# A change to a kernel

A Trainium2 kernel in raw Bass. Each change is traced through the code before it is run; then its result is given, and at the end why.

## The kernel

This version passes the check below. Parts that the changes do not touch are left out, as marked.

~~~python
from contextlib import ExitStack
import numpy as np
import concourse.bass as bass
from concourse import mybir
F32 = mybir.dt.float32
F32R = mybir.dt.float32r
I32 = mybir.dt.int32
ACT = mybir.ActivationFunctionType
ALU = mybir.AluOpType
P = 128
D = 128
TABLES = 26
VECS = TABLES + 1
LOOKUPS = 10
LOOK_ROWS = 1000
LOOK_K = 125
LOOK_CH = LOOK_ROWS // LOOK_K
UNIT_CH = LOOK_CH // 2
LOAD_K = LOOK_K // 16 * 16
RAWS = 4
SLOTS = 5
TURN_UNIT = SLOTS - 1
GATHERS = TABLES - LOOKUPS
ROWS = GATHERS
ROW = 28
HALF = ROW // 2
FOLD = HALF - 1
QUAD = 32
Y_PARTS = P // QUAD
PAIRS = VECS * (VECS - 1) // 2
CHUNKS = 3
CHUNK = PAIRS // CHUNKS
GROUP = 4
GROUPS = GATHERS // GROUP
HALF_GATHERS = GATHERS // 2
HALF_GROUPS = HALF_GATHERS // GROUP
DUOS = LOOKUPS // 2
DUO_BANK = (2, 0, 1, 0, 1)
DUO_BACK = (5, 3, 3, 2, 2)
EARLY = 4
PARTS = 4
GRAM_PARTS = tuple(QUAD * n // PARTS for n in range(PARTS + 1))
H1, H2 = 512, 256
def pair_rows(fields):
    vector = [0] + [1 + f for f in fields]
    rows = []
    for i in range(FOLD):
        for p in range(VECS):
            a, b = (p, i + HALF) if p < i + HALF else (i, p - FOLD)
            a, b = sorted((vector[a], vector[b]))
            rows.append(a * VECS - a * (a + 1) // 2 + b - a - 1)
    return np.array(rows)
def build(nc, dense_rows, ids, look_ids, tables, look_tables, w1_dense, w1_pairs, b1, w2, b2, w3,
          fold_mask, identity, row_numbers, out):
    batch = dense_rows.shape[1]
    tiles = batch // P
    pairs = tiles // 2
    assert tiles % 2 == 0 and pairs >= 3 and len(tables) == GATHERS and GROUPS == 4
    PAIR = 2 * P
    with ExitStack() as ctx:
        def sb(name, shape, dt=F32):
            return ctx.enter_context(nc.sbuf_tensor(name, shape, dt))
        def psum(name, shape):
            return ctx.enter_context(nc.psum_tensor(name, shape, F32))
        def sem(name):
            return ctx.enter_context(nc.semaphore(name))
        ids_sb = sb("ids_sb", [P, tiles, GATHERS], I32)
        vecs = [sb(f"vecs{j}", [P, ROWS, D]) for j in range(2)]
        vecs_both = sb("vecs_T", [D, 2, P, ROW])
        vecs_T = [vecs_both[:, j, :, :] for j in range(2)]
        raw = [sb(f"raw{k}", [P, LOOK_CH * D]) for k in range(RAWS)]
# ... lines 72 to 74 left out
        STEP_IDS = LOOKUPS // 2
        step_ids = [sb(f"step_ids{a}", [P, STEP_IDS, PAIR], I32) for a in range(2)]
        onehot = sb("onehot", [LOOK_K, SLOTS, UNIT_CH, PAIR], F32R)
        looked = sb("looked", [D, LOOKUPS, PAIR])
        row_no = sb("row_no", [P, LOOK_CH])
        gram_rows = sb("gram_rows", [P, 2, FOLD, QUAD])
        pair_rows_sb = sb("pair_rows_sb", [P, PAIRS])
        block_ip = pair_rows_sb[:, :].rearrange("p (i m) -> p i m", i=FOLD)
        dense_new = sb("dense_new", [D, PAIR])
        dense_T = sb("dense_T", [D, PAIR])
        pairs_T = sb("pairs_T", [P, CHUNKS, PAIR])
        h1_T = raw[3][:, 0:H1 // P * PAIR].rearrange("p (c b) -> p c b", c=H1 // P)
        h2_T = raw[0][:, 0:H2 // P * PAIR].rearrange("p (c b) -> p c b", c=H2 // P)
        y_rows = raw[1][:, 0:PAIR // Y_PARTS]
        w1_sb = sb("w1_sb", [P, 1 + CHUNKS, H1])
        w2_sb = sb("w2_sb", [P, H1 // P, H2])
        b2_sb = sb("b2_sb", [P, H2 // P])
        w3_sb = sb("w3_sb", [P, H2 // P, QUAD])
        ident = sb("ident", [P, P])
        mask = sb("mask", [P, FOLD, FOLD], I32)
        look_odd = psum("look_odd", [D, 512])
        vec_act = [psum(f"vec_act{j}", [P, GROUP, P]) for j in range(2)]
        gram = psum("gram", [P, QUAD, QUAD])
        small = psum("small", [P, 512])
        hid1 = psum("hid1", [P, 2, PAIR])
        look_bank = psum("look_ps", [D, 512])
        hid1_bank = hid1[:, :, :].rearrange("p o b -> p (o b)")
        look_ps = [look_bank[:, :], look_odd[:, :], hid1_bank]
        pairs_ps = small[:, 0:CHUNKS * P].rearrange("p (c b) -> p c b", c=CHUNKS)
        hid2 = hid1
        y_ps = small[:, 0:PAIR // Y_PARTS]
        pairs_end = look_bank[:, 0:CHUNKS * P].rearrange("p (c b) -> p c b", c=CHUNKS)
        gram_banks = gram[:, :, :].rearrange("p g n -> p (g n)")
        vec_banks = [bank[:, :, :].rearrange("p v b -> p (v b)") for bank in vec_act]
        hid1_end = [look_bank[:, 0:PAIR], gram_banks[:, 0:PAIR], gram_banks[:, 512:512 + PAIR], vec_banks[0][:, 0:PAIR]]
        hid2_end = [small[:, 0:PAIR], vec_banks[1][:, 0:PAIR]]
        y_ends = [hid1[:, 0, 0:PAIR // Y_PARTS], look_odd[:, 0:PAIR // Y_PARTS]]
        def raw_table(f):
            return raw[f % RAWS][0:LOOK_K, :].rearrange("p (c d) -> p c d", c=LOOK_CH)
        w1_dense_raw = raw[LOOKUPS % RAWS][:, 0:2 * H1].rearrange("p (c n) -> p c n", c=2)
        ids_in = sem("ids_in")
        dense_new_in, dense_in = sem("dense_new_in"), sem("dense_in")
# ... lines 117 to 120 left out
        table_high, table_split = sem("table_high"), sem("table_split")
# ... lines 122 to 125 left out
        ident_in, weights_in, mask_in, row_no_in = sem("ident_in"), sem("weights_in"), sem("mask_in"), sem("row_no_in")
        dve_set, w1d_summed = sem("dve_set"), sem("w1d_summed")
        turned, copied = sem("turned"), sem("copied")
        dense_placed = sem("dense_placed")
        gram_ready, gram_turned = sem("gram_ready"), sem("gram_turned")
        half_turned, half_copied, folded = sem("half_turned"), sem("half_copied"), sem("folded")
        pairs_ready, pairs_copied = sem("pairs_ready"), sem("pairs_copied")
        h1_ready, h1_copied = sem("h1_ready"), sem("h1_copied")
        h2_ready, h2_copied = sem("h2_ready"), sem("h2_copied")
        y_ready, y_copied, y_out = sem("y_ready"), sem("y_copied"), sem("y_out")
        def at(n):
            return bass.ds(n * P, P)
        def positive(n):
            return not isinstance(n, int) or n > 0
        FIRST_TURN, SECOND_TURN = 4, 4
        def q_bank(j, q):
            return q % 2
        def units(a):
            return [(i, (a * LOOKUPS + i) // 2, (a * LOOKUPS + i) % 2) for i in range(LOOKUPS)]
        with nc.Block() as block:
            @block.sync
            def _(sp):
                def load_dense_new(pair):
                    if positive(pair):
                        sp.wait_ge(dense_placed, 2 * pair)
                    sp.dma_start(dense_new[:, :], dense_rows[:, bass.ds(pair * PAIR, PAIR)]).then_inc(dense_new_in, 16)
                def load_dense(pair):
                    if positive(pair):
                        sp.wait_ge(h1_ready, 2 * pair)
                    sp.dma_start(dense_T[:, :], dense_rows[:, bass.ds(pair * PAIR, PAIR)]).then_inc(dense_in, 16)
                def load_step(s, a, pair, tables=slice(0, STEP_IDS), loaded=None):
                    if positive(s - 1):
                        sp.wait_ge(onehot_made, LOOKUPS * (s - 1))
                    count = (tables.stop - tables.start) * PAIR
                    src = look_ids[a, bass.ds(pair * STEP_IDS * PAIR + tables.start * PAIR, count)]
                    sp.dma_start(step_ids[a][:, tables, :].rearrange("p f b -> p (f b)"),
                                 src.unsqueeze(0).broadcast_to([P, count])).then_inc(loaded or step_ids_in[a], 16)
                def load_table(f):
                    if f >= RAWS:
                        sp.wait_ge(table_split, f - RAWS + 1)
                    src = look_tables[f].rearrange("(p c) d -> p c d", c=LOOK_CH)
                    for rows in (slice(0, LOAD_K), slice(LOAD_K, LOOK_K)):
                        sp.dma_start(raw_table(f)[rows], src[rows]).then_inc(table_in[f], 16)
                def load_weight(dst, src):
                    sp.dma_start(dst, src).then_inc(weights_in, 16)
                sp.dma_start(ids_sb[:, :, :], ids).then_inc(ids_in, 16)
                sp.dma_start(row_no[:, :], row_numbers).then_inc(row_no_in, 16)
                load_step(0, 0, 0, slice(0, 1), first_ids_in)
                load_table(0)
                load_step(0, 0, 0, slice(1, STEP_IDS))
                load_table(1)
                sp.dma_start(ident[:, :], identity).then_inc(ident_in, 16)
                load_dense_new(0)
                load_table(2)
                load_step(1, 1, 0)
                load_table(3)
                for f in range(4, LOOKUPS):
                    load_table(f)
                load_dense(0)
                load_step(2, 0, 1)
                sp.dma_start(mask[:, :, :].rearrange("p i q -> p (i q)"), fold_mask).then_inc(mask_in, 16)
                load_weight(b2_sb[:, :], b2)
                load_weight(w3_sb[:, :, :].rearrange("p c n -> p (c n)"), w3)
                load_weight(w1_sb[0:CHUNK, 1:3, :], w1_pairs[0:2 * CHUNK, :].rearrange("(c k) n -> k c n", k=CHUNK))
                load_weight(w1_sb[0:CHUNK, 3, :], w1_pairs[2 * CHUNK:3 * CHUNK, :])
                load_weight(w1_sb[CHUNK:CHUNK + 1, 3, :], b1)
                load_weight(w2_sb[:, :, :], w2.rearrange("(c k) n -> k c n", k=P))
                sp.wait_ge(table_split, LOOKUPS - RAWS + 1)
                sp.dma_start(w1_dense_raw, w1_dense.rearrange("(c k) n -> k c n", k=D)).then_inc(w1_dense_in, 16)
                load_step(3, 1, 1)
                load_dense_new(1)
                with sp.Fori(2, pairs) as r:
                    load_step(2 * r, 0, r)
                    load_step(2 * r + 1, 1, r)
                    load_dense(r - 1)
                    load_dense_new(r)
                load_dense(pairs - 1)
                sp.wait_ge(y_out, 16 * (pairs + 1))
            @block.gpsimd
            def _(pool):
                def gather(t):
                    j = t % 2
                    if t >= 2:
                        pool.wait_ge(turned, GROUPS * (t - 1))
                    for k in range(GATHERS):
                        nc.gpsimd.indirect_dma_start(
                            out=vecs[j][:, k, :], out_offset=None, in_=tables[k],
                            in_offset=bass.IndirectOffsetOnAxis(ap=ids_sb[:, t, k:k + 1], axis=0),
                        ).then_inc(gathered[j][k // HALF_GATHERS], 16)
                pool.wait_ge(ids_in, 16)
                for t in range(tiles):
                    gather(t)
            @block.tensor
            def _(pe):
                def turn_group(t, j, q):
                    n = GROUPS * t + q
                    if positive(n - 1):
                        pe.wait_ge(copied, n - 1)
                    for v in range(GROUP):
                        last = nc.tensor.transpose(vec_act[q_bank(j, q)][:, v, :], vecs[j][:, q * GROUP + v, :],
                                                   ident[:, :])
                    last.then_inc(turned, 1)
                def rows_in(j, pair, half):
                    pe.wait_ge(gathered[j][half], 16 * HALF_GATHERS * (pair + 1))
                def turn_half(t, j, pair, half):
                    rows_in(j, pair, half)
                    for q in range(HALF_GROUPS) if half == 0 else range(HALF_GROUPS, GROUPS):
                        turn_group(t, j, q)
                def look_up(s, a, pair, i):
# ... lines 235 to 237 left out
                    if isinstance(pair, int) and pair == 0 and half == 0:
                        pe.wait_ge(table_split, f + 1)
                    pe.wait_ge(onehot_made, LOOKUPS * s + i + 1)
                    if half == 0 and f % 2 == 0 and positive(DUOS * pair + duo + 1 - DUO_BACK[duo]):
                        pe.wait_ge(looked_up, DUOS * pair + duo + 1 - DUO_BACK[duo])
# ... lines 243 to 250 left out
                    last.then_inc(onehot_used, 1)
                def pairs_out(t, j, pair, bank=pairs_ps):
                    pe.wait_ge(folded, t + 1)
                    if positive(t):
                        pe.wait_ge(pairs_copied, t)
                    if j == 0 and positive(pair - 1):
                        pe.wait_ge(y_copied, pair)
                    for c in range(CHUNKS):
                        last = nc.tensor.transpose(
                            bank[0:CHUNK, c, :],
                            pair_rows_sb[:, c * CHUNK:(c + 1) * CHUNK], ident[:, :])
                    last.then_inc(pairs_ready, 1)
                def layer1_operands(o):
                    cols = slice(o * P, (o + 1) * P)
                    operands = [(w1_sb[:, 0, cols], dense_T[:, :])]
                    for c in range(CHUNKS):
                        k = CHUNK + (c == CHUNKS - 1)
                        operands.append((w1_sb[0:k, 1 + c, cols], pairs_T[0:k, c, :]))
                    return operands
                def layer2_operand(o, c):
                    return w2_sb[:, c, o * P:(o + 1) * P], h1_T[:, c, :]
                def layer1(m, half, look=True):
                    if half == 0:
                        pe.wait_ge(pairs_copied, 2 * m + 2)
                        pe.wait_ge(dense_in, 16 * (m + 1))
                        if positive(m):
                            pe.wait_ge(h2_copied, m + 1)
                        if look:
                            pe.wait_ge(looked_up, DUOS * (m + 2) + 1)
                    if half == 1:
                        pe.wait_ge(h1_copied, 2 * m + 1)
                    for o in range(2):
                        for c, operand in enumerate(layer1_operands(2 * half + o)):
                            last = nc.tensor.matmul(hid1[:, o, :], *operand, start=c == 0, stop=c == CHUNKS)
                    last.then_inc(h1_ready, 1)
                def layer2(m, *halves):
                    for o in halves or range(H2 // P):
                        if o == 0:
                            pe.wait_ge(h1_copied, 2 * m + 2)
                        for c in range(H1 // P):
                            last = nc.tensor.matmul(hid2[:, o, :], *layer2_operand(o, c),
                                                    start=c == 0, stop=c == H1 // P - 1)
                        if o == H2 // P - 1:
                            last.then_inc(h2_ready, 1)
                def layer3_parts(bank):
                    for c in range(H2 // P):
                        for g in range(Y_PARTS):
                            last = nc.tensor.matmul(bank[g * QUAD:(g + 1) * QUAD, :], w3_sb[:, c, :],
                                                    h2_T[:, c, g * PAIR // Y_PARTS:(g + 1) * PAIR // Y_PARTS],
                                                    start=c == 0, stop=c == H2 // P - 1)
                    return last
                def layer3(m, bank=y_ps):
                    pe.wait_ge(h2_copied, m + 2)
                    if bank is y_ps:
                        pe.wait_ge(pairs_copied, 2 * m + 3)
                    layer3_parts(bank).then_inc(y_ready, 1)
                def gram_part(j, part):
                    for g in range(GRAM_PARTS[part], GRAM_PARTS[part + 1]):
                        for s in range(P // QUAD):
                            v = vecs_T[j][:, s * QUAD + g, :]
                            last = nc.tensor.matmul(
                                gram[s * QUAD:s * QUAD + VECS, g, 0:2 * FOLD], v[:, 0:VECS],
                                v.rearrange("d (h n) -> d h n", h=2)[:, :, 0:FOLD], start=True, stop=True)
                    return last
                def wait_for_vecs(t, j, pair):
                    pe.wait_ge(copied, GROUPS * (t + 1))
                    pe.wait_ge(dense_placed, t + 1)
                    if j == 0:
                        pe.wait_ge(looked_up, DUOS * (pair + 1))
                        if positive(pair):
                            pe.wait_ge(early_merged, pair)
                    elif positive(pair):
                        pe.wait_ge(late_merged, 2 * pair)
                    if positive(t):
                        pe.wait_ge(gram_turned, t)
                def gram_first(t, j, pair):
                    wait_for_vecs(t, j, pair)
                    gram_part(j, 0)
                    gram_part(j, 1)
                def gram_second(j):
                    gram_part(j, 2)
                    gram_part(j, 3).then_inc(gram_ready, 1)
                def tile(t, j, pair, first=False, mlp=True):
                    n, k, ahead = t + 1, 1 - j, pair + j
                    def unit(i):
                        look_up(t + 2, j, pair + 1, i)
                    if mlp and j == 1:
                        layer1(pair - 1, 1)
                    rows_in(k, ahead, 0)
                    unit(0)
                    turn_group(n, k, 0)
                    unit(1)
                    turn_group(n, k, 1)
                    if not first:
                        pairs_out(t - 1, j, pair)
                    unit(2)
                    unit(3)
                    unit(4)
                    if not mlp:
                        gram_first(t, j, pair)
                    if mlp and j == 1:
                        layer2(pair - 1)
                    unit(5)
                    rows_in(k, ahead, 1)
                    turn_group(n, k, 2)
                    unit(6)
                    turn_group(n, k, 3)
                    unit(7)
                    if mlp and j == 0:
                        layer1(pair - 1, 0)
                    unit(8)
                    if mlp:
                        gram_first(t, j, pair)
                        gram_second(j)
                    if mlp and j == 1:
                        layer3(pair - 1)
                    unit(9)
                    if not mlp:
                        gram_second(j)
                pe.wait_ge(dve_set, 3)
                for i in range(LOOKUPS):
                    if i == FIRST_TURN:
                        pe.wait_ge(ident_in, 16)
# ... lines 374 to 387 left out
                gram_first(last - 1, 0, pairs - 1)
                pairs_out(last - 2, 0, pairs - 1)
                layer1(pairs - 2, 0, look=False)
                gram_second(0)
                turn_half(last, 1, pairs - 1, 0)
                turn_half(last, 1, pairs - 1, 1)
                layer1(pairs - 2, 1)
                gram_first(last, 1, pairs - 1)
                pairs_out(last - 1, 1, pairs - 1, bank=pairs_end)
                layer2(pairs - 2, 0)
                gram_second(1)
                layer2(pairs - 2, 1)
                pe.wait_ge(dense_in, 16 * pairs)
                pe.wait_ge(pairs_copied, last)
                end_ops = [layer1_operands(o) for o in range(H1 // P)]
                for o in (0, 3):
                    nc.tensor.matmul(hid1_end[o], *end_ops[o][0], start=True, stop=False)
                pe.wait_ge(gram_turned, tiles)
                for o in (1, 2):
                    nc.tensor.matmul(hid1_end[o], *end_ops[o][0], start=True, stop=False)
                layer3(pairs - 2, y_ends[0])
                pairs_out(last, 1, pairs)
                pe.wait_ge(pairs_copied, tiles)
                for o in range(H1 // P):
                    for c in range(1, 1 + CHUNKS):
# ... lines 413 to 422 left out
                layer3_parts(y_ends[1]).then_inc(y_ready, 1)
            def copy_group(engine_copy, bank, j, q):
                lo = 1 + q * GROUP
                return engine_copy(vecs_T[j][:, :, lo:lo + GROUP], bank[:, :, :].rearrange("d v b -> d b v"))
            @block.vector
            def _(dve):
                def turn(t):
                    dve.wait_ge(gram_ready, t + 1)
                    nc.vector.transpose(gram_rows[:, :, :, :].rearrange("p h n m -> p (h n m)"),
                                        gram[:, :, 0:2 * FOLD].rearrange("p g n -> p n g")).then_inc(gram_turned, 1)
                    dve.wait_ge(gram_turned, t + 1)
                    if positive(t):
                        dve.wait_ge(pairs_ready, t)
                    nc.vector.tensor_copy(block_ip, gram_rows[:, 1, :, 0:VECS]).then_inc(half_copied, 1)
                    dve.wait_ge(half_copied, t + 1)
                    dve.sem_inc(fold_begun, 1)
                    nc.vector.copy_predicated(block_ip[:, :, HALF:VECS], mask[:, :, :],
                                              gram_rows[:, 0, :, 1:HALF]).then_inc(folded, 1)
                def make_unit(s, a, i, f, half):
                    if positive(LOOKUPS * s + i + 1 - SLOTS):
                        dve.wait_ge(onehot_used, LOOKUPS * s + i + 1 - SLOTS)
                    for c in range(UNIT_CH):
                        ch = half * UNIT_CH + c
                        last = nc.vector.tensor_scalar(
                            onehot[:, i % SLOTS, c, :], step_ids[a][0:LOOK_K, f - a * LOOKUPS // 2, :],
                            row_no[0:LOOK_K, ch:ch + 1], None, ALU.is_equal)
                    last.then_inc(onehot_made, 1)
                def take_low(f):
                    dve.wait_ge(table_high, f + 1)
                    nc.vector.tensor_tensor(look_lo[:, f, :, :], raw_table(f), look_hi[:, f, :, :].bitcast(F32),
                                            ALU.subtract).then_inc(table_split, 1)
                def tile(t, j, pair, first=False, look=True):
                    made = units(j)
                    def unit(i):
                        if look:
                            make_unit(t + 2, j, *made[i])
                    if look:
                        dve.wait_ge(step_ids_in[j], 16 * (pair + 2))
                    for i in range(TURN_UNIT):
                        unit(i)
                    if not first:
                        turn(t - 1)
                    for i in range(TURN_UNIT, LOOKUPS):
                        unit(i)
                nc.vector.memset(gram[:, 0:16, :], 0.0).then_inc(dve_set, 1)
                nc.vector.memset(gram[:, 16:32, :], 0.0).then_inc(dve_set, 1)
                nc.vector.memset(pairs_T[96:P, CHUNKS - 1, :], 1.0).then_inc(dve_set, 1)
                dve.wait_ge(row_no_in, 16)
                dve.wait_ge(first_ids_in, 16)
                for s in range(2):
                    for i, f, half in units(s):
                        if i == 2 * (1 - s):
                            dve.wait_ge(step_ids_in[s], 16)
                        make_unit(s, s, i, f, half)
                        if half == 1:
                            take_low(f)
                tile(0, 0, 0, first=True)
                dve.wait_ge(mask_in, 16)
                tile(1, 1, 0)
                dve.wait_ge(w1_dense_in, 16)
                nc.vector.tensor_tensor(w1_sb[:, 0, :], w1_dense_raw[:, 0, :], w1_dense_raw[:, 1, :],
                                        ALU.add).then_inc(w1d_summed, 1)
                with dve.Fori(1, pairs - 1) as r:
                    tile(2 * r, 0, r)
                    tile(2 * r + 1, 1, r)
                last = tiles - 1
                turn(last - 2)
                dve.wait_ge(folded, last - 1)
                turn(last - 1)
                def turn_half(h):
                    return nc.vector.transpose(gram_rows[:, h, :, :].rearrange("p n m -> p (n m)"),
                                               gram[:, :, h * FOLD:(h + 1) * FOLD].rearrange("p g n -> p n g"))
                dve.wait_ge(gram_ready, tiles)
                dve.wait_ge(folded, last)
                turn_half(1).then_inc(half_turned, 1)
                turn_half(0).then_inc(gram_turned, 1)
                dve.wait_ge(gram_turned, tiles)
                dve.wait_ge(half_copied, tiles)
                dve.sem_inc(fold_begun, 1)
                nc.vector.copy_predicated(block_ip[:, :, HALF:VECS], mask[:, :, :],
                                          gram_rows[:, 0, :, 1:HALF]).then_inc(folded, 1)
            @block.scalar
            def _(act):
                def copy(t, j, q):
                    act.wait_ge(turned, GROUPS * t + q + 1)
                    copy_group(nc.scalar.copy, vec_act[q_bank(j, q)], j, q).then_inc(copied, 1)
                def place_dense(t, j, pair):
                    act.wait_ge(dense_new_in, 16 * (pair + 1))
                    nc.scalar.copy(vecs_T[j][:, :, 0], dense_new[:, j * P:(j + 1) * P]).then_inc(dense_placed, 1)
                def copy_pairs(t, j, bank=pairs_ps):
                    act.wait_ge(pairs_ready, t + 1)
                    nc.scalar.copy(pairs_T[0:CHUNK, :, j * P:(j + 1) * P], bank[0:CHUNK, :, :]).then_inc(pairs_copied, 1)
                def relu1(m, half):
                    act.wait_ge(h1_ready, 2 * m + half + 1)
                    nc.scalar.activation(h1_T[:, 2 * half:2 * half + 2, :], hid1[:, :, :], ACT.Relu).then_inc(h1_copied, 1)
                def relu2(m):
                    act.wait_ge(h2_ready, m + 1)
                    nc.scalar.activation(h2_T[:, 0, :], hid2[:, 0, :], ACT.Relu, bias=b2_sb[:, 0:1])
                    nc.scalar.activation(h2_T[:, 1, :], hid2[:, 1, :], ACT.Relu,
                                         bias=b2_sb[:, 1:2]).then_inc(h2_copied, 1)
                def result(m, bank=y_ps):
                    act.wait_ge(y_ready, m + 1)
                    act.wait_ge(y_out, 16 * (m + 1))
                    nc.scalar.copy(y_rows, bank).then_inc(y_copied, 1)
                    act.wait_ge(y_copied, m + 2)
                    act.dma_start(out[bass.ds(m * Y_PARTS, Y_PARTS), :], y_rows[0:P:QUAD, :]).then_inc(y_out, 16)
                def take_looked(s, a, pair, i):
                    _, f, half = units(a)[i]
# ... lines 531 to 534 left out
                    tables = bank.rearrange("d (v j b) -> d v j b", v=2, j=2)
                    act.wait_ge(onehot_used, LOOKUPS * s + i + 1)
                    if isinstance(pair, int) and pair == 0:
                        nc.scalar.copy(vecs_both[:, :, :, 1 + ROWS + lo:1 + ROWS + f + 1].rearrange("d j b v -> d v j b"),
                                       tables).then_inc(looked_up, 1)
                    elif f < EARLY:
                        if f == 1 and positive(pair - 1):
                            act.wait_ge(early_merged, pair - 1)
                            act.wait_ge(late_merged, 2 * pair - 3)
                        nc.scalar.copy(looked[:, lo:f + 1, :].rearrange("d v b -> d (v b)"), bank).then_inc(looked_up, 1)
                    else:
                        if f == EARLY + 1 and positive(pair - 1):
                            act.wait_ge(late_merged, 2 * (pair - 1))
                        nc.scalar.copy(vecs_T[0][:, :, 1 + ROWS + lo:1 + ROWS + f + 1].rearrange("d b v -> d v b"),
                                       tables[:, :, 0, :])
                        nc.scalar.copy(looked[:, lo:f + 1, P:PAIR], tables[:, :, 1, :]).then_inc(looked_up, 1)
                def merge(j, pair, early):
                    fs = slice(0, EARLY) if early else slice(EARLY, LOOKUPS)
                    act.wait_ge(looked_up, DUOS * pair + fs.stop // 2)
                    done = early_merged if j == 0 else late_merged
                    nc.scalar.copy(vecs_T[j][:, :, 1 + ROWS + fs.start:1 + ROWS + fs.stop].rearrange("d b v -> d v b"),
                                   looked[:, fs, j * P:(j + 1) * P]).then_inc(done, 1)
                def tile(t, j, pair, first=False, mlp=True, look=True):
                    n, k = t + 1, 1 - j
                    def unit(i):
                        if look:
                            take_looked(t + 2, j, pair + 1, i)
                    if mlp and j == 1:
                        relu1(pair - 1, 1)
                    copy(n, k, 0)
                    copy(n, k, 1)
                    if not first:
                        copy_pairs(t - 1, 1 - j)
                    place_dense(n, k, pair + j)
                    if j == 0 and not first:
                        merge(1, pair, True)
                    if j == 1:
                        merge(0, pair + 1, True)
                    unit(1)
                    unit(3)
                    copy(n, k, 2)
                    unit(5)
                    copy(n, k, 3)
                    if j == 0 and not first:
                        merge(1, pair, False)
                    unit(7)
                    if mlp and j == 0:
                        relu1(pair - 1, 0)
                    if mlp and j == 1:
                        relu2(pair - 1)
                    unit(9)
                    if mlp and j == 1:
                        result(pair - 1)
                def take_high(f):
                    act.wait_ge(table_in[f], 2 * 16)
                    nc.scalar.copy(look_hi[:, f, :, :], raw_table(f)).then_inc(table_high, 1)
                act.sem_inc(y_out, 16)
                act.sem_inc(h2_copied, 1)
# ... lines 593 to 596 left out
                for s in range(2):
                    for i, f, half in units(s):
# ... lines 599 to 606 left out
                        if half == 1 and f + ahead < LOOKUPS:
                            take_high(f + ahead)
                tile(0, 0, 0, first=True, mlp=False)
                act.wait_ge(dve_set, 3)
                act.wait_ge(weights_in, 6 * 16)
                tile(1, 1, 0, mlp=False)
                with act.Fori(1, pairs - 1) as r:
                    tile(2 * r, 0, r)
                    tile(2 * r + 1, 1, r)
                last = tiles - 1
                copy_pairs(last - 2, 1)
                merge(1, pairs - 1, True)
                merge(1, pairs - 1, False)
                place_dense(last, 1, pairs - 1)
                relu1(pairs - 2, 0)
                for q in range(GROUPS):
                    copy(last, 1, q)
                relu1(pairs - 2, 1)
                copy_pairs(last - 1, 0, pairs_end)
                relu2(pairs - 2)
                act.wait_ge(half_turned, 1)
                act.wait_ge(pairs_ready, last)
                nc.scalar.copy(block_ip, gram_rows[:, 1, :, 0:VECS]).then_inc(half_copied, 1)
                copy_pairs(last, 1)
                result(pairs - 2, y_ends[0])
                for o in range(H1 // P):
                    act.wait_ge(h1_ready, 2 * (pairs - 1) + o + 1)
                    nc.scalar.activation(h1_T[:, o, :], hid1_end[o], ACT.Relu).then_inc(h1_copied, 1)
                for o in range(H2 // P):
                    act.wait_ge(h2_ready, pairs - 1 + o + 1)
                    nc.scalar.activation(h2_T[:, o, :], hid2_end[o], ACT.Relu, bias=b2_sb[:, o:o + 1]).then_inc(h2_copied, 1)
                result(pairs - 1, y_ends[1])
def kernel(**inputs):
# ... lines 640 to 643 left out
    dense = np.ascontiguousarray(np.asarray(inputs["r_dense_proj"]).T)
    ids = np.asarray(inputs["ids"])
    small = [f for f in range(TABLES) if inputs[f"tbl_{f}"].shape[0] == LOOK_ROWS][:LOOKUPS]
    large = [f for f in range(TABLES) if f not in small]
    arrays = {
        "dense": dense,
        "ids": np.ascontiguousarray(ids[:, large].reshape(-1, P, GATHERS).transpose(1, 0, 2)),
        "look_ids": np.ascontiguousarray(ids[:, small].T.reshape(2, LOOKUPS // 2, -1, 2 * P).transpose(0, 2, 1, 3)
                                         .reshape(2, -1)),
        "w1_dense": np.ascontiguousarray(np.concatenate([w1[0:D], w1[D + PAIRS:]], axis=0)),
# ... lines 654 to 666 left out
    ap = {name: nc.dram_tensor(name, a.shape, mybir.dt.from_np(a.dtype), kind="ExternalInput").ap()
          for name, a in arrays.items()}
    out = nc.dram_tensor("y", (dense.shape[1] * Y_PARTS // (2 * P), 2 * P // Y_PARTS), F32, kind="ExternalOutput").ap()
    build(nc, ap["dense"], ap["ids"], ap["look_ids"], [ap[f"tbl_{f}"] for f in large],
          [ap[f"tbl_{f}"] for f in small], ap["w1_dense"], ap["w1_pairs"], ap["b1"], ap["w2"], ap["b2"],
          ap["w3"], ap["fold_mask"], ap["identity"], ap["row_numbers"], out)
    r = run_bass_kernel_spmd(nc, [arrays], core_ids=[0])
    return np.ascontiguousarray(r.results[0]["y"]).reshape(dense.shape[1], 1)
~~~

## The check

Each version is built for the chip and then run in the instruction-level simulator with its race detector on. The run must end, and the outputs must be finite and agree with the reference within bounds. A version can fail by a data race, a semaphore race, a deadlock, NaN or inf, wrong values, a read of memory that it has not written, or a refusal by the build. The simulator fills memory that was never written with NaN and refuses most reads of bytes that still belong to an earlier tile. The race detector takes semaphore waits and drains, with what follows from them, as order. Queue order serves between TensorE's matmuls and transposes, except in the row-tile case below; on another engine it does not order a compute instruction's write after an earlier compute instruction's read, whatever the distance. It also counts as data races, when nothing orders them, two engines on one PSUM bank and 32-partition quadrant, reads included; two matmuls from different row tiles of one tiling mode into one bank and quadrant; and two Pool instructions in which different Q7 cores both read or both write the same 16 partitions, the cores being counted from each operand's start partition. A wait on an engine's compute instruction covers its earlier compute instructions. Most reads of SBUF or PSUM bytes last written under another tensor's name are refused, padding included.

## Change 1, to the kernel above

~~~diff
--- before.py
+++ after.py
@@ -38,8 +38,9 @@
 DUO_BANK = (2, 0, 1, 0, 1)
 DUO_BACK = (5, 3, 3, 2, 2)
 EARLY = 4
-PARTS = 4
-GRAM_PARTS = tuple(QUAD * n // PARTS for n in range(PARTS + 1))
+HALF_SLOTS = QUAD // 2
+BANK_SLOTS = HALF_SLOTS // 2
+SLOT = 4 * FOLD
 H1, H2 = 512, 256
 def pair_rows(fields):
     vector = [0] + [1 + f for f in fields]
@@ -77,6 +78,7 @@
         onehot = sb("onehot", [LOOK_K, SLOTS, UNIT_CH, PAIR], F32R)
         looked = sb("looked", [D, LOOKUPS, PAIR])
         row_no = sb("row_no", [P, LOOK_CH])
+        gram_sb = sb("gram_sb", [P, QUAD, 2 * FOLD])
         gram_rows = sb("gram_rows", [P, 2, FOLD, QUAD])
         pair_rows_sb = sb("pair_rows_sb", [P, PAIRS])
         block_ip = pair_rows_sb[:, :].rearrange("p (i m) -> p i m", i=FOLD)
@@ -94,7 +96,7 @@
         mask = sb("mask", [P, FOLD, FOLD], I32)
         look_odd = psum("look_odd", [D, 512])
         vec_act = [psum(f"vec_act{j}", [P, GROUP, P]) for j in range(2)]
-        gram = psum("gram", [P, QUAD, QUAD])
+        gram = psum("gram", [P, 2, 512])
         small = psum("small", [P, 512])
         hid1 = psum("hid1", [P, 2, PAIR])
         look_bank = psum("look_ps", [D, 512])
@@ -104,7 +106,7 @@
         hid2 = hid1
         y_ps = small[:, 0:PAIR // Y_PARTS]
         pairs_end = look_bank[:, 0:CHUNKS * P].rearrange("p (c b) -> p c b", c=CHUNKS)
-        gram_banks = gram[:, :, :].rearrange("p g n -> p (g n)")
+        gram_banks = gram[:, :, :].rearrange("p b n -> p (b n)")
         vec_banks = [bank[:, :, :].rearrange("p v b -> p (v b)") for bank in vec_act]
         hid1_end = [look_bank[:, 0:PAIR], gram_banks[:, 0:PAIR], gram_banks[:, 512:512 + PAIR], vec_banks[0][:, 0:PAIR]]
         hid2_end = [small[:, 0:PAIR], vec_banks[1][:, 0:PAIR]]
@@ -127,7 +129,7 @@
         dve_set, w1d_summed = sem("dve_set"), sem("w1d_summed")
         turned, copied = sem("turned"), sem("copied")
         dense_placed = sem("dense_placed")
-        gram_ready, gram_turned = sem("gram_ready"), sem("gram_turned")
+        gram_ready, gram_saved, gram_turned = sem("gram_ready"), sem("gram_saved"), sem("gram_turned")
         half_turned, half_copied, folded = sem("half_turned"), sem("half_copied"), sem("folded")
         pairs_ready, pairs_copied = sem("pairs_ready"), sem("pairs_copied")
         h1_ready, h1_copied = sem("h1_ready"), sem("h1_copied")
@@ -304,14 +306,24 @@
                     if bank is y_ps:
                         pe.wait_ge(pairs_copied, 2 * m + 3)
                     layer3_parts(bank).then_inc(y_ready, 1)
-                def gram_part(j, part):
-                    for g in range(GRAM_PARTS[part], GRAM_PARTS[part + 1]):
-                        for s in range(P // QUAD):
-                            v = vecs_T[j][:, s * QUAD + g, :]
+                def gram_half(j, half):
+                    pairs_of = vecs_T[j].rearrange("d (s b) v -> d s (b v)", s=4)
+                    wanted = vecs_T[j].rearrange("d (s b) (h n) -> d s b h n", s=4, h=2)
+                    for b in range(half * HALF_SLOTS, (half + 1) * HALF_SLOTS):
+                        slot = b % HALF_SLOTS
+                        lo = slot % BANK_SLOTS * SLOT
+                        bank = gram[:, slot // BANK_SLOTS, lo:lo + SLOT]
+                        if b < QUAD - 1:
+                            for s in (0, 2):
+                                last = nc.tensor.matmul(
+                                    bank[s * QUAD:(s + 2) * QUAD, :], pairs_of[:, s:s + 2, b * ROW:b * ROW + QUAD],
+                                    wanted[:, s:s + 2, b, :, 0:FOLD], start=True, stop=True)
+                            continue
+                        for s in range(4):
                             last = nc.tensor.matmul(
-                                gram[s * QUAD:s * QUAD + VECS, g, 0:2 * FOLD], v[:, 0:VECS],
-                                v.rearrange("d (h n) -> d h n", h=2)[:, :, 0:FOLD], start=True, stop=True)
-                    return last
+                                bank[s * QUAD:s * QUAD + VECS, s % 2 * 2 * FOLD:(s % 2 + 1) * 2 * FOLD],
+                                vecs_T[j][:, s * QUAD + b, 0:VECS], wanted[:, s, b, :, 0:FOLD], start=True, stop=True)
+                    last.then_inc(gram_ready, 1)
                 def wait_for_vecs(t, j, pair):
                     pe.wait_ge(copied, GROUPS * (t + 1))
                     pe.wait_ge(dense_placed, t + 1)
@@ -322,14 +334,13 @@
                     elif positive(pair):
                         pe.wait_ge(late_merged, 2 * pair)
                     if positive(t):
-                        pe.wait_ge(gram_turned, t)
+                        pe.wait_ge(gram_saved, 2 * t)
                 def gram_first(t, j, pair):
                     wait_for_vecs(t, j, pair)
-                    gram_part(j, 0)
-                    gram_part(j, 1)
-                def gram_second(j):
-                    gram_part(j, 2)
-                    gram_part(j, 3).then_inc(gram_ready, 1)
+                    gram_half(j, 0)
+                def gram_second(t, j):
+                    pe.wait_ge(gram_saved, 2 * t + 1)
+                    gram_half(j, 1)
                 def tile(t, j, pair, first=False, mlp=True):
                     n, k, ahead = t + 1, 1 - j, pair + j
                     def unit(i):
@@ -341,13 +352,12 @@
                     turn_group(n, k, 0)
                     unit(1)
                     turn_group(n, k, 1)
-                    if not first:
-                        pairs_out(t - 1, j, pair)
                     unit(2)
                     unit(3)
                     unit(4)
-                    if not mlp:
-                        gram_first(t, j, pair)
+                    if not first:
+                        pairs_out(t - 1, j, pair)
+                    gram_first(t, j, pair)
                     if mlp and j == 1:
                         layer2(pair - 1)
                     unit(5)
@@ -359,14 +369,10 @@
                     if mlp and j == 0:
                         layer1(pair - 1, 0)
                     unit(8)
-                    if mlp:
-                        gram_first(t, j, pair)
-                        gram_second(j)
+                    unit(9)
+                    gram_second(t, j)
                     if mlp and j == 1:
                         layer3(pair - 1)
-                    unit(9)
-                    if not mlp:
-                        gram_second(j)
                 pe.wait_ge(dve_set, 3)
                 for i in range(LOOKUPS):
                     if i == FIRST_TURN:
@@ -388,21 +394,21 @@
                 gram_first(last - 1, 0, pairs - 1)
                 pairs_out(last - 2, 0, pairs - 1)
                 layer1(pairs - 2, 0, look=False)
-                gram_second(0)
+                gram_second(last - 1, 0)
                 turn_half(last, 1, pairs - 1, 0)
                 turn_half(last, 1, pairs - 1, 1)
                 layer1(pairs - 2, 1)
                 gram_first(last, 1, pairs - 1)
                 pairs_out(last - 1, 1, pairs - 1, bank=pairs_end)
                 layer2(pairs - 2, 0)
-                gram_second(1)
+                gram_second(last, 1)
                 layer2(pairs - 2, 1)
                 pe.wait_ge(dense_in, 16 * pairs)
                 pe.wait_ge(pairs_copied, last)
                 end_ops = [layer1_operands(o) for o in range(H1 // P)]
                 for o in (0, 3):
                     nc.tensor.matmul(hid1_end[o], *end_ops[o][0], start=True, stop=False)
-                pe.wait_ge(gram_turned, tiles)
+                pe.wait_ge(gram_saved, 2 * tiles)
                 for o in (1, 2):
                     nc.tensor.matmul(hid1_end[o], *end_ops[o][0], start=True, stop=False)
                 layer3(pairs - 2, y_ends[0])
@@ -427,9 +433,11 @@
             @block.vector
             def _(dve):
                 def turn(t):
-                    dve.wait_ge(gram_ready, t + 1)
+                    dve.wait_ge(gram_saved, 2 * t + 2)
+                    if positive(t):
+                        dve.wait_ge(folded, t)
                     nc.vector.transpose(gram_rows[:, :, :, :].rearrange("p h n m -> p (h n m)"),
-                                        gram[:, :, 0:2 * FOLD].rearrange("p g n -> p n g")).then_inc(gram_turned, 1)
+                                        gram_sb[:, :, :].rearrange("p g n -> p n g")).then_inc(gram_turned, 1)
                     dve.wait_ge(gram_turned, t + 1)
                     if positive(t):
                         dve.wait_ge(pairs_ready, t)
@@ -464,8 +472,8 @@
                         turn(t - 1)
                     for i in range(TURN_UNIT, LOOKUPS):
                         unit(i)
-                nc.vector.memset(gram[:, 0:16, :], 0.0).then_inc(dve_set, 1)
-                nc.vector.memset(gram[:, 16:32, :], 0.0).then_inc(dve_set, 1)
+                nc.vector.memset(gram[:, 0, :], 0.0).then_inc(dve_set, 1)
+                nc.vector.memset(gram[:, 1, :], 0.0).then_inc(dve_set, 1)
                 nc.vector.memset(pairs_T[96:P, CHUNKS - 1, :], 1.0).then_inc(dve_set, 1)
                 dve.wait_ge(row_no_in, 16)
                 dve.wait_ge(first_ids_in, 16)
@@ -487,12 +495,11 @@
                     tile(2 * r + 1, 1, r)
                 last = tiles - 1
                 turn(last - 2)
-                dve.wait_ge(folded, last - 1)
                 turn(last - 1)
                 def turn_half(h):
                     return nc.vector.transpose(gram_rows[:, h, :, :].rearrange("p n m -> p (n m)"),
-                                               gram[:, :, h * FOLD:(h + 1) * FOLD].rearrange("p g n -> p n g"))
-                dve.wait_ge(gram_ready, tiles)
+                                               gram_sb[:, :, h * FOLD:(h + 1) * FOLD].rearrange("p g n -> p n g"))
+                dve.wait_ge(gram_saved, 2 * tiles)
                 dve.wait_ge(folded, last)
                 turn_half(1).then_inc(half_turned, 1)
                 turn_half(0).then_inc(gram_turned, 1)
@@ -512,6 +519,17 @@
                 def copy_pairs(t, j, bank=pairs_ps):
                     act.wait_ge(pairs_ready, t + 1)
                     nc.scalar.copy(pairs_T[0:CHUNK, :, j * P:(j + 1) * P], bank[0:CHUNK, :, :]).then_inc(pairs_copied, 1)
+                def save_gram(t, half):
+                    act.wait_ge(gram_ready, 2 * t + half + 1)
+                    if half == 0 and positive(t):
+                        act.wait_ge(gram_turned, t)
+                    slots = gram[:, :, 0:BANK_SLOTS * SLOT].rearrange("p b (k s n) -> p b k s n", k=BANK_SLOTS, s=2)
+                    kept = gram_sb[:, half * HALF_SLOTS:(half + 1) * HALF_SLOTS, :].rearrange(
+                        "p (b k) n -> p b k n", b=2)
+                    for s in range(4):
+                        rows = slice(s * QUAD, (s + 1) * QUAD)
+                        last = nc.scalar.copy(kept[rows], slots[rows, :, :, s % 2, :])
+                    last.then_inc(gram_saved, 1)
                 def relu1(m, half):
                     act.wait_ge(h1_ready, 2 * m + half + 1)
                     nc.scalar.activation(h1_T[:, 2 * half:2 * half + 2, :], hid1[:, :, :], ACT.Relu).then_inc(h1_copied, 1)
@@ -563,8 +581,6 @@
                         relu1(pair - 1, 1)
                     copy(n, k, 0)
                     copy(n, k, 1)
-                    if not first:
-                        copy_pairs(t - 1, 1 - j)
                     place_dense(n, k, pair + j)
                     if j == 0 and not first:
                         merge(1, pair, True)
@@ -572,6 +588,9 @@
                         merge(0, pair + 1, True)
                     unit(1)
                     unit(3)
+                    if not first:
+                        copy_pairs(t - 1, 1 - j)
+                    save_gram(t, 0)
                     copy(n, k, 2)
                     unit(5)
                     copy(n, k, 3)
@@ -583,6 +602,7 @@
                     if mlp and j == 1:
                         relu2(pair - 1)
                     unit(9)
+                    save_gram(t, 1)
                     if mlp and j == 1:
                         result(pair - 1)
                 def take_high(f):
@@ -614,15 +634,19 @@
                     tile(2 * r, 0, r)
                     tile(2 * r + 1, 1, r)
                 last = tiles - 1
-                copy_pairs(last - 2, 1)
                 merge(1, pairs - 1, True)
                 merge(1, pairs - 1, False)
                 place_dense(last, 1, pairs - 1)
+                save_gram(last - 1, 0)
+                copy_pairs(last - 2, 1)
                 relu1(pairs - 2, 0)
+                save_gram(last - 1, 1)
                 for q in range(GROUPS):
                     copy(last, 1, q)
                 relu1(pairs - 2, 1)
+                save_gram(last, 0)
                 copy_pairs(last - 1, 0, pairs_end)
+                save_gram(last, 1)
                 relu2(pairs - 2)
                 act.wait_ge(half_turned, 1)
                 act.wait_ge(pairs_ready, last)
~~~

### Trace

**1. The diff, hunk by hunk.**
- Constants: PARTS and GRAM_PARTS go; HALF_SLOTS=16, BANK_SLOTS=8, SLOT=52 arrive.
- New SBUF tensor `gram_sb` [128,32,26] fp32, 3328 bytes per partition.
- `gram` becomes [128,2,512], still two banks. `gram_banks` follows.
- New semaphore `gram_saved`; `gram_ready` now rises twice a tile.
- `gram_half`: matmuls with 64 output partitions for b<31, single-quadrant ones for b=31.
- `wait_for_vecs` and `gram_second` wait on `gram_saved`.
- PE `tile`: `pairs_out` and `gram_first` come after unit 4, `gram_second` after unit 9.
- PE tail: new arguments and a `gram_saved` wait.
- DVE: `turn` and `turn_half` read `gram_sb`; the memsets are reshaped.
- ACT: `save_gram` is added, `copy_pairs` moves, the tail is reordered.

Lines are partly left out of `kernel`, `look_up`, `take_looked` and the start of the ACT block; nothing is guessed from them.

**2. PSUM geometry.** Eight slots of 52 fp32 make 416 columns of a 512-column bank. For b=15, slot=15, bank 1, lo=364, end 416: inside. For b=31 the same slot is reused in the second half. The output `bank[s*QUAD:(s+2)*QUAD, :]` is [64,52]; the moving operand `wanted[:, s:s+2, b, :, 0:FOLD]` is 2·2·13=52 columns. Start partitions are 0 and 64. The shapes agree, and every matmul stays in one bank.

**3. Is the wanted block picked?** Output row s·32+v holds vector v of sample s·32+b against both samples of the duo. `slots[rows, :, :, s % 2, :]` takes the 26 columns of its own sample. `kept` maps half·16 + bank·8 + k to that b. For b=31 the column offset `s % 2 * 2 * FOLD` puts the block in the same place. The values of rows 0..26 are right.

**4. Which bytes does the stationary operand read?** `pairs_of[:, s:s+2, b * ROW:b * ROW + QUAD]` reads 32 columns of a 28-column row. For b=0 these are vectors 0..27 of sample 0 and vectors 0..3 of sample 1. For b=30 the end is 30·28+32=872, within 896. The bounds hold, and b=31, which would reach 900, is branched off.

Who writes column 27? The printed writers of `vecs_both` are these. `place_dense` writes column 0. `copy_group` has lo=1+4q with q at most 3, so columns 1..16. `take_looked` and `merge` write `1+ROWS+lo:1+ROWS+f+1` and `1 + ROWS + fs.stop`, so 17..26 at most. No printed line writes column 27 in either j.

Did the old code read it? The old stationary was `v[:, 0:VECS]`, 0..26. The moving view with `h=2` and `0:FOLD` gives 0..12 and 14..26. Column 27 was padding that nothing read, so nothing needed to set it. The three `dve_set` memsets touch `gram` and `pairs_T`, not `vecs_both`.

So the first `gram_half(0, 0)`, at b=0, s=0, loads column 27 of samples 0 and 32, which no printed line has written. That is certain on every schedule.

**5. Where would those bytes go?** The product lands in output rows 27 and 59 (and 91, 123) of `gram`. `save_gram` copies all 32 rows of each quadrant, so it reads them and writes them to `gram_sb`. The 32×32 transpose puts them in m=27 of `gram_rows`; `gram_rows[:, 1, :, 0:VECS]` and `1:HALF` drop them. The final output would be untouched, but the fill is NaN, and the read happens at the matmul.

**6. Order for `gram`.** PE waits `gram_saved, 2 * t` before the first half and `2 * t + 1` before the second. ACT increments on the last of four copies, and a wait on it covers the earlier ones. For t=0, `pe.wait_ge(dve_set, 3)` covers the memsets. In the tail `pe.wait_ge(gram_saved, 2 * tiles)` precedes the writes of `hid1_end[1]` and `[2]`. No bank collision remains.

**7. Order for `gram_sb` and `gram_rows`.** `save_gram(t, 0)` waits `gram_turned` t; the second half follows on the same engine after that wait. DVE waits `gram_saved, 2 * t + 2`. `turn` now waits `folded, t`, which covers the earlier reader of `gram_rows`; in the tail `dve.wait_ge(folded, last)` stands.

**8. Can the new order deadlock?** Middle trip, t=4: PE unit 4 needs one-hot unit 4, which DVE makes after `turn(3)`. That waits `gram_saved` 8, given by ACT at the end of tile 3, after PE's `gram_second(3)`. It also waits `pairs_ready` 3, from `pairs_out(2)` in PE tile 3. PE `pairs_out(3)` then waits `folded` 4. ACT passes unit 3, then `copy_pairs(3)` and `save_gram(4, 0)`, in PE's order. `layer1(pair-1, 0)` with m=1 needs `pairs_copied` 4, met by that `copy_pairs`. `turn_group(5, 1, 2)` needs `copied` 21; ACT made copies 0 and 1 first. `gram_second` needs `gram_saved` 9, met.

First trip: `gram_first(0)` needs nothing from `gram_saved`. Tail: PE does gram_first(last-1), pairs_out(last-2), layer1, gram_second; ACT does save, copy_pairs, relu1, save, in the same order. For the last tile, ACT saves half 0, copies pairs, saves half 1, then runs relu2, matching PE. No cycle appears.

**9. Space.** The printed tensors come near the limit, but the tensors on lines 72 to 74 and the batch are unseen, so the total cannot be formed. This leaves a small doubt for a refusal.

**10. Engine rules.** ACT reads PSUM and writes fp32 SBUF at partitions 0, 32, 64, 96; DVE transposes SBUF to SBUF. The Trainium skill allows both.

**11. Weighing.** Ordering and placement close. The read of column 27 in step 4 does not: it is met at the first gram matmul, before anything else could go wrong. A non-finite result on the way is the other name this could get. A write in unseen lines is the only escape. The forecast is a read of memory never written.

Verdict before the run: it reads memory that it has not written, or goes out of bounds (chance of passing: 12 in 100).

### Result

The version was refused by the build.

~~~text
AssertionError: matmul: the stationary operand (lhsT) lowers to [[7168, 128], [896, 2], [1, 32]], which must be a [K, M] pattern with exactly one free dimension (got 3 dims including the partition dim); slice or rearrange lhsT so its free dims merge (the compiler back end: "RHS AP can only have one free dimension")
  line 386, in _: tile(0, 0, 0, first=True, mlp=False)
  line 360, in tile: gram_first(t, j, pair)
  line 340, in gram_first: gram_half(j, 0)
  line 318, in gram_half: last = nc.tensor.matmul(
~~~

## Why change 1 failed

Another version passed the same check. Against the failing version (the hunks that bear on the fault; 9 others are left out):

~~~diff
--- before.py
+++ after.py
@@ -22,8 +22,8 @@
 TURN_UNIT = SLOTS - 1
 GATHERS = TABLES - LOOKUPS
 ROWS = GATHERS
-ROW = 28
-HALF = ROW // 2
+ROW = 32
+HALF = 14
 FOLD = HALF - 1
 QUAD = 32
 Y_PARTS = P // QUAD
@@ -307,22 +308,16 @@
                         pe.wait_ge(pairs_copied, 2 * m + 3)
                     layer3_parts(bank).then_inc(y_ready, 1)
                 def gram_half(j, half):
-                    pairs_of = vecs_T[j].rearrange("d (s b) v -> d s (b v)", s=4)
-                    wanted = vecs_T[j].rearrange("d (s b) (h n) -> d s b h n", s=4, h=2)
-                    for b in range(half * HALF_SLOTS, (half + 1) * HALF_SLOTS):
-                        slot = b % HALF_SLOTS
-                        lo = slot % BANK_SLOTS * SLOT
-                        bank = gram[:, slot // BANK_SLOTS, lo:lo + SLOT]
-                        if b < QUAD - 1:
-                            for s in (0, 2):
-                                last = nc.tensor.matmul(
-                                    bank[s * QUAD:(s + 2) * QUAD, :], pairs_of[:, s:s + 2, b * ROW:b * ROW + QUAD],
-                                    wanted[:, s:s + 2, b, :, 0:FOLD], start=True, stop=True)
-                            continue
-                        for s in range(4):
+                    rows = vecs_T[j].rearrange("d b v -> d (b v)")
+                    wanted = vecs_T[j][:, :, 0:2 * HALF].rearrange("d b (h n) -> d b h n", h=2)
+                    for n in range(half * HALF_SLOTS, (half + 1) * HALF_SLOTS):
+                        lo = n % BANK_SLOTS * SLOT
+                        bank = gram[:, n % HALF_SLOTS // BANK_SLOTS, lo:lo + SLOT]
+                        for g in range(2):
+                            b = (g * QUAD + n) * 2
                             last = nc.tensor.matmul(
-                                bank[s * QUAD:s * QUAD + VECS, s % 2 * 2 * FOLD:(s % 2 + 1) * 2 * FOLD],
-                                vecs_T[j][:, s * QUAD + b, 0:VECS], wanted[:, s, b, :, 0:FOLD], start=True, stop=True)
+                                bank[g * 2 * QUAD:(g + 1) * 2 * QUAD, :], rows[:, b * ROW:(b + 2) * ROW],
+                                wanted[:, b:b + 2, :, 0:FOLD], start=True, stop=True)
                     last.then_inc(gram_ready, 1)
                 def wait_for_vecs(t, j, pair):
                     pe.wait_ge(copied, GROUPS * (t + 1))
@@ -373,7 +368,7 @@
                     gram_second(t, j)
                     if mlp and j == 1:
                         layer3(pair - 1)
-                pe.wait_ge(dve_set, 3)
+                pe.wait_ge(dve_set, 5)
                 for i in range(LOOKUPS):
                     if i == FIRST_TURN:
                         pe.wait_ge(ident_in, 16)
@@ -475,6 +470,8 @@
                 nc.vector.memset(gram[:, 0, :], 0.0).then_inc(dve_set, 1)
                 nc.vector.memset(gram[:, 1, :], 0.0).then_inc(dve_set, 1)
                 nc.vector.memset(pairs_T[96:P, CHUNKS - 1, :], 1.0).then_inc(dve_set, 1)
+                for j in range(2):
+                    nc.vector.memset(vecs_T[j][:, :, VECS:ROW], 0.0).then_inc(dve_set, 1)
                 dve.wait_ge(row_no_in, 16)
                 dve.wait_ge(first_ids_in, 16)
                 for s in range(2):
~~~

The message states the rule: the stationary operand of a matmul must be a [K, M] pattern with exactly one free dimension. The failing operand is `pairs_of[:, s:s+2, b * ROW:b * ROW + QUAD]`. `pairs_of` views a tile as four blocks of 32 samples, each 32·28 = 896 elements long. The slice takes two blocks and 32 adjacent elements of each, which is steps and counts [896, 2] and [1, 32] under the partition dimension [7168, 128]. Two free dimensions merge only if the outer step equals the inner extent; 896 is not 32, so they stay apart. The assertion fires on the first trip, from `gram_first(t, j, pair)` in `tile(0, 0, 0, first=True, mlp=False)`.

The passing version sets `ROW = 32` and takes `rows[:, b * ROW:(b + 2) * ROW]`, two neighbouring samples in one run of 64 elements: one free dimension, still 64 output partitions. This cures the cause.

The old kernel's stationary operand, `v[:, 0:VECS]`, was one run of 27 elements and met the rule.

On a chip. The build refuses this version, so no program exists and nothing reaches a chip.

The trace in hindsight. Step 2 went wrong. It checked the output `[64,52]` and the 52 moving columns and concluded "The shapes agree", without writing the stationary operand as steps and counts. Step 4 quoted `pairs_of[:, s:s+2, b * ROW:b * ROW + QUAD]` and checked its bounds and who wrote its bytes, not its steps. The rearrange "d (s b) v -> d s (b v)" with `ROW = 28` gives the outer step 896 against a run of 32, so two free dimensions were visible. Step 10 examined the ACT and DVE operands and passed over the matmul's.

Step 4's unwritten column 27 is supported by the printed writers, but a refusal by the build precedes any read, so it could not come first; no run shows it. Step 11's "before anything else could go wrong" is therefore false. The passing version fills that padding with `nc.vector.memset(vecs_T[j][:, :, VECS:ROW], 0.0)` and raises the PE's wait to `pe.wait_ge(dve_set, 5)`. Step 9's remaining doubt about a refusal concerned space, not this operand. Its claim that the printed tensors come near the limit is also false: without `ids_sb`, whose size depends on the batch, they sum to about 126 KiB per partition, against about 208 KiB usable.

To carry over. When a change widens a matmul's stationary operand to cover several samples, write its lowered steps and counts and confirm that the free dimensions merge into one. Do this before asking who wrote the bytes, because a build refusal comes before any read.
